# A change to a kernel

A Trainium2 kernel in raw Bass. Each change is traced through the code before it is run; then its result is given, and at the end why.

## The inputs

From the reference program:

~~~python
kernel_name = 'mk_adj_preln_d1_adj_r2_1c3452'
~~~

The reference program's inputs, by name, type and shape:

~~~text
x: float32 [2048, 256]
adj: int32 [2048, 2048]
nodemask: int32 [2048]
L0_gnn_h_target: float32 [2048, 256]
L0_gnn_ln1_scale: float32 [256]
L0_gnn_ln1_bias: float32 [256]
L0_gnn_Wq: float32 [256, 256]
L0_gnn_bq: float32 [256]
L0_gnn_Wk: float32 [256, 256]
L0_gnn_bk: float32 [256]
L0_gnn_Wv: float32 [256, 256]
L0_gnn_bv: float32 [256]
L0_gnn_Wo: float32 [256, 256]
L0_gnn_bo: float32 [256]
L0_gnn_ln2_scale: float32 [256]
L0_gnn_ln2_bias: float32 [256]
L0_gnn_W1: float32 [256, 1024]
L0_gnn_W2: float32 [1024, 256]
~~~

## The kernel

This version passes the check below. Parts that the changes do not touch are left out, as marked.

~~~python
from contextlib import ExitStack
import concourse.bass as bass
from concourse import mybir
F32 = mybir.dt.float32
F32R = mybir.dt.float32r
BF16 = mybir.dt.bfloat16
I32 = mybir.dt.int32
ACT = mybir.ActivationFunctionType
ALU = mybir.AluOpType
AX_X = mybir.AxisListType.X
P = 128
HEADS = 8
HD = 32
EPS = 1e-5
SAFE = 60.0
MASKED = -(2.0 ** 100)
CHUNK = 512
TILES = CHUNK // P
RING = 8
SLOTS = 2
RSQRT_GUESS = 0x5F3759DF
NEWTON = 3
def graph_attention(nc, x, adj, nodemask, h_target, ln1_scale, ln1_bias, Wq, bq, Wk, bk, Wv, bv, Wo, bo,
                    ln2_scale, ln2_bias, W1, W2, out):
    S, D = x.shape
    FF = W1.shape[1]
    NCH = S // CHUNK
    ST = S // P
    DC = D // P
    FC = FF // P
    GROUPS = D // P
    PER = P // HD
    PAIRS = PER // 2
    UG = ST * PAIRS
    UNITS = GROUPS * UG
    AUX = 3 * HD
    KROWS = AUX + 2
    QSCALE = float(HD) ** -0.5
    STACKS = 16 * 3 * PER
    HALF = ST // 2
    ZROW = 64
    ADDED = [0, 1, 3, 6, 8, 11, 13]
    AHEAD = SLOTS + 2
    TAKEN = [i for i in range(ST) if i not in ADDED]
    OPS = (len(ADDED) - 1) * PAIRS
    ADDS = GROUPS * OPS
    def add_index(g, i, pair):
        return g * OPS + max(ADDED.index(i) - 1, 0) * PAIRS + pair
    x_rows = x.rearrange("(n p) d -> p n d", p=P)
    ht_rows = h_target.rearrange("(n p) d -> p n d", p=P)
    out_rows = out.rearrange("(n p) d -> p n d", p=P)
    adj_rows = adj.rearrange("(n p) s -> n p s", p=P)
    ht_saved = nc.dram_tensor("ht_saved", [S, D], F32).ap()
    hts_rows = ht_saved.rearrange("(n p) d -> p n d", p=P)
    ctx_saved = nc.dram_tensor("ctx_saved", [D, S], F32).ap()
    sums_saved = nc.dram_tensor("sums_saved", [HEADS, S], F32).ap()
    inverse_saved = nc.dram_tensor("inverse_saved", [HEADS, S], F32).ap()
    with ExitStack() as ctx:
        def sb(name, shape, dt, scope=ctx):
            return scope.enter_context(nc.sbuf_tensor(name, shape, dt))
        def sem(name):
            return ctx.enter_context(nc.semaphore(name))
        slot = [ctx.enter_context(nc.psum_tensor(f"slot{i}", [P, 2, CHUNK], F32)) for i in range(SLOTS)]
        acc = ctx.enter_context(nc.psum_tensor("acc", [P, 2, CHUNK], F32))
        side = ctx.enter_context(nc.psum_tensor("side", [P, 2, CHUNK], F32))
# ... lines 66 to 77 left out
        stats = sb("stats", [P, TILES, 6], F32)
        moments = sb("moments", [P, TILES, 2], F32)
        rstd = sb("rstd", [P, TILES, 1], F32)
        variance = sb("variance", [P, HALF, 1], F32)
        newton = sb("newton", [P, HALF, 1], F32)
# ... lines 83 to 91 left out
        V = sb("V", [P, ST, D], F32, att)
# ... lines 93 to 106 left out
        rows = sb("rows", [P, TILES, D], F32, att)
        with ExitStack() as parts:
            late_hi = sb("late_hi", [P, DC, CHUNK], F32R, parts)
            late_lo = sb("late_lo", [P, DC, CHUNK], F32R, parts)
# ... lines 111 to 204 left out
        rows_in = sem("rows_in")
        norm_t = sem("norm_t")
        ht_kept = sem("ht_kept")
        turned = sem("turned")
# ... lines 209 to 215 left out
        split_lo = sem("split_lo")
        stacked = sem("stacked")
        q_zeroed = sem("q_zeroed")
        norms = sem("norms")
        norm_max = sem("norm_max")
        bound_col = sem("bound_col")
        bound_row = sem("bound_row")
        flag_ready = sem("flag_ready")
        flag_read = sem("flag_read")
        adj_in = sem("adj_in")
        mask_turned = sem("mask_turned")
        mask_tested = sem("mask_tested")
        q_copied = sem("q_copied")
        max_adj_in = sem("max_adj_in")
        max_tested = sem("max_tested")
        max_scored = sem("max_scored")
        max_masked = sem("max_masked")
        max_taken = sem("max_taken")
        max_col = sem("max_col")
        max_turned = sem("max_turned")
        max_split = sem("max_split")
        max_stacked = sem("max_stacked")
        scored = sem("scored")
        masked = sem("masked")
        exped = sem("exped")
# ... lines 241 to 275 left out
        gate = {n: sem(f"gate_{n}") for n in ("sp", "pool", "dve", "pe")}
        block = ctx.enter_context(nc.Block())
        def three(mm, dst, a_hi, a_lo, b_hi, b_lo, first, last):
            mm(dst, a_hi, b_hi, start=first, stop=False)
            mm(dst, a_hi, b_lo, start=False, stop=False)
            return mm(dst, a_lo, b_hi, start=False, stop=last)
        def stat_steps(n):
            return 2 * n + 3 + 3 * NEWTON
        LN_STEPS = stat_steps(TILES) + TILES
        def layer_stats(dve, src, st, mo, rs, n, signal, base):
# ... lines 286 to 302 left out
            for k in range(NEWTON):
# ... lines 304 to 310 left out
                dve.wait_ge(signal, done + 6 + 3 * k)
        def layer_apply(src, mo, rs, n, signal):
            for t in range(n):
                nc.vector.tensor_scalar(src[:, t, :], src[:, t, :], mo[:, t, 0:1], rs[:, t, :],
                                        ALU.subtract, ALU.mult).then_inc(signal, 1)
        def of_chunk(c):
            return bass.ds(c * TILES, TILES)
        def cols(c):
            return bass.ds(c * CHUNK, CHUNK)
        INV = 4
        EARLY_COLS = (NCH - 1) * CHUNK
        def packed(saved_sums, part):
            ts = slice(0, EARLY_COLS) if part == 0 else slice(EARLY_COLS, S)
            n = (EARLY_COLS if part == 0 else CHUNK) * HEADS // P
            return saved_sums[:, ts].rearrange("h (a b) -> h a b", b=n)
        def places(part):
            n = EARLY_COLS * HEADS // P
            return slice(0, n) if part == 0 else slice(n, HEADS * S // P)
        def row_vector(v):
            return v.rearrange("(o d) -> o d", o=1).to_broadcast([P, D])
        KBUF = [(proj, proj_hi), (proj_odd, proj_hi_odd)]
        qst_flat = qst[:].rearrange("p b h t -> p (b h) t")
        mask_flat = maskT[:].rearrange("p b i t -> p (b i) t")
        def qpart(c):
            return (1 - c % 2) * HEADS
        @block.sync
        def _(sp):
            def after(semaphore, value):
                sp.wait_ge(semaphore, value)
                sp.sem_inc(gate["sp"], 1)
            def turn_mask(c, t, par):
                after(adj_in, 16 * (c * TILES + t + 1))
                if isinstance(c, int) and c == 0:
                    dst = mask_flat[:, 0:ST, t * P:(t + 1) * P]
                else:
                    dst = mask_flat[:, bass.ds(par * ST, ST), t * P:(t + 1) * P]
                sp.dma_start_transpose(dst, adj_raw[:]).then_inc(mask_turned, 16)
            def keep_rows(src, c):
                after(norm_t, (c + 1) * LN_STEPS)
                sp.dma_start(hts_rows[:, of_chunk(c), :], src[:]).then_inc(ht_kept, 16)
            def stack_queries(c):
# ... lines 352 to 362 left out
                sp.dma_start(dst.rearrange("r (k z) -> r k z", z=ZROW),
                             zeros[:, None, :].to_broadcast([2, HEADS * CHUNK // ZROW, ZROW])
                             ).then_inc(q_zeroed, 16)
            def load_flag():
                return sp.value_load(flag[0:1, 0:1], min_val=0, max_val=1)
            def find_maximum(c, general):
                with sp.If(general):
                    after(stacked, STACKS * (c + 1))
                    after(norms, c + 1)
                    for k in range(HEADS // 2):
                        if k > 1:
                            after(max_masked, (c * HEADS // 2 + k - 1) * TILES * PAIRS * 2)
                        sp.dma_start(qcopy[k % 2][0:AUX],
                                     qst_flat[0:AUX, bass.ds(qpart(c) + 2 * k, 2), :].bitcast(F32)
                                     ).then_inc(q_copied, 16)
                    after(max_split, 2 * c + 2)
                    after(q_zeroed, 16 * (c + 1))
                    for t in range(TILES):
                        for part in range(2):
                            sp.dma_start(
                                qst_flat[AUX + part:AUX + part + 1, bass.ds(qpart(c), HEADS),
                                         t * P:(t + 1) * P].bitcast(F32),
                                mrow[t * HEADS:(t + 1) * HEADS, part, :].bitcast(F32)).then_inc(max_stacked, 16)
                with sp.Else():
                    sp.sem_inc(q_copied, 16 * (HEADS // 2))
                    sp.sem_inc(max_stacked, 16 * 2 * TILES)
            def save_context(c, g):
                G = c * GROUPS + g
                after(evacuated, 2 * (G + 1) + 1)
                sp.dma_start(ctx_saved[g * P:(g + 1) * P, cols(c)], evac[:]).then_inc(saved, 16)
                after(evacuated, 2 * (G + 1) + 2)
                sp.dma_start(sums_saved[g * PER:(g + 1) * PER, cols(c)], evac[0:P:HD, :]).then_inc(saved, 16)
            def load_sums(part):
                sp.dma_start(sums[:, places(part)], packed(sums_saved, part)).then_inc(sums_in, 16)
            def store_inverses(part):
                sp.wait_ge(inverted, INV * (part + 1))
                sp.dma_start(packed(inverse_saved, part), sums[:, places(part)]).then_inc(inverses_out, 16)
            def column(v):
                return v.rearrange("(g p) -> p g", p=P)
# ... lines 402 to 422 left out
            stack_queries(0)
            sp.sem_inc(saved, 32)
            sp.wait_ge(flag_ready, 2)
            general = load_flag()
            sp.sem_inc(flag_read, 1)
            find_maximum(0, general)
            def front(c):
                after(norms, c)
                after(max_turned, c)
                sp.dma_start(rows[:], ht_rows[:, of_chunk(c), :]).then_inc(rows_in, 16)
                after(mask_tested, 4 * c)
                after(masked, (c - 1) * UNITS + SLOTS + 1)
                turn_mask(c, 0, c % 2)
                keep_rows(rows, c)
                turn_mask(c, 1, c % 2)
                turn_mask(c, 2, c % 2)
                after(scored, (c - 1) * UNITS + 1)
                stack_queries(c)
# ... lines 441 to 454 left out
            sp.wait_ge(mask_turned, 16 * TILES * NCH)
            sp.wait_ge(scored, c * UNITS + 1)
            sp.wait_ge(masked, c * UNITS + SLOTS + 1)
            sp.dma_start(wo_raw[:], Wo.rearrange("(c p) n -> p c n", p=P)).then_inc(w3_in, 16)
            sp.dma_start(w1_raw[:], W1.rearrange("(c p) n -> p c n", p=P)).then_inc(w3_in, 16)
# ... lines 460 to 466 left out
            sp.wait_ge(saved, 32 * (NCH * GROUPS + 1))
            sp.wait_ge(used, NCH * UNITS + RING)
            sp.wait_ge(closed, NCH * GROUPS + 1)
            sp.sem_inc(stage3, 1)
            def load_mix(c):
                sp.dma_start(ht[:], hts_rows[:, of_chunk(c), :]).then_inc(ht_in, 16)
                for g in range(GROUPS):
                    heads = inverse_saved[g * PER:(g + 1) * PER, cols(c)]
                    sp.dma_start(dT[:, g, :], heads[:, None, :].to_broadcast([PER, HD, CHUNK])).then_inc(mix_in, 16)
                sp.dma_start(cT[:], ctx_saved.rearrange("(g p) t -> p g t", p=P)[:, :, cols(c)]).then_inc(mix_in, 16)
# ... lines 477 to 497 left out
        def _(pool):
            def after(semaphore, value):
                pool.wait_ge(semaphore, value)
                pool.sem_inc(gate["pool"], 1)
            def load_adj(c, t, first=False):
                if not first:
                    after(mask_turned, 16 * (c * TILES + t))
                pool.dma_start(adj_raw[:], adj_rows[bass.ds(c * TILES + t, 1)].rearrange("o p s -> (o p) s")
                               ).then_inc(adj_in, 16)
# ... lines 507 to 540 left out
            nc.gpsimd.tensor_tensor(whole[:].bitcast(F32R), whole[:], hi[:], ALU.subtract).then_inc(k_split_lo, 1)
            def turned_lo(c, hi, lo):
                pool.wait_ge(hi_ready, c + 1)
                nc.gpsimd.tensor_tensor(lo, turned_full, hi.bitcast(F32), ALU.subtract).then_inc(lo_ready, 1)
            def queries_lo(c):
                pool.wait_ge(squared, c + 1)
                pool.wait_ge(split_hi, c + 1)
                nc.gpsimd.tensor_tensor(proj[:].bitcast(F32R), proj[:], proj_hi[:], ALU.subtract
                                        ).then_inc(split_lo, 1)
            def find_maximum(c, general):
                with pool.If(general):
                    for k in range(HEADS // 2):
                        for t in range(TILES):
                            if k or t:
                                after(max_masked, ((c * HEADS // 2 + k) * TILES + t) * 2 * 2)
                            pool.dma_start(adj_raw[:], adj_rows[bass.ds(c * TILES + t, 1)].rearrange(
                                "o p s -> (o p) s")).then_inc(max_adj_in, 16)
                    after(max_masked, (c + 1) * TILES * 2 * HEADS)
                with pool.Else():
                    pool.sem_inc(max_adj_in, 16 * TILES * HEADS // 2)
            pool.wait_ge(v_projected, NCH)
            turned_lo(0, rT_hi[:], rT_lo[:])
            queries_lo(0)
            pool.wait_ge(flag_ready, 2)
            general = pool.value_load(flag[0:1, 0:1], min_val=0, max_val=1)
            pool.sem_inc(flag_read, 1)
            after(mask_turned, 16 * TILES)
            find_maximum(0, general)
            def add_up(c, g, i, pair):
                def at(tile):
                    return probs[:, ((g * ST + tile) * PAIRS + pair) % RING]
                k = c * ADDS + add_index(g, i, pair)
                pool.wait_ge(exped, c * UNITS + (g * ST + i) * PAIRS + pair + 1)
                if i == ADDED[1]:
                    after(closed, c * GROUPS + g + 1)
                    nc.gpsimd.tensor_tensor(psum2[:, pair], at(ADDED[0]), at(i), ALU.add).then_inc(added, 1)
                else:
                    after(added, k - PAIRS + 1 + 1)
                    nc.gpsimd.tensor_tensor(psum2[:, pair], psum2[:, pair], at(i), ALU.add).then_inc(added, 1)
            def chunk(c, last):
                todo = {
                    (0, 1): lambda: load_adj(c + 1, 0), (0, 6): lambda: load_adj(c + 1, 1),
                    (0, 8): lambda: turned_lo(c + 1, late_hi[:], late_lo[:]), (0, 11): lambda: load_adj(c + 1, 2),
                    (0, 13): lambda: queries_lo(c + 1), (1, 3): lambda: load_adj(c + 1, 3)}
                if last:
                    todo = {(0, 6): lambda: weight_lo(0), (0, 11): lambda: weight_lo(1), (1, 11): lambda: weight_lo(2)}
                for g in range(GROUPS):
                    for i in ADDED[1:]:
                        for pair in range(PAIRS):
                            add_up(c, g, i, pair)
                        if (g, i) in todo:
                            todo[g, i]()
            def weight_lo(k):
                dst, src, hi = ((wo_lo, wo_raw[:], wo_hi), (w1_lo, w1_raw[:], w1_hi), (w2_lo, w2_raw, w2_hi))[k]
                pool.wait_ge(w3_hi, k + 1)
                nc.gpsimd.tensor_tensor(dst[:], src, hi[:].bitcast(F32), ALU.subtract).then_inc(w3_lo, 1)
            pool.sem_inc(added, 1)
            with pool.Fori(0, NCH - 1) as c:
                chunk(c, False)
                after(flag_ready, 2 * (c + 1) + 2)
                general = pool.value_load(flag[0:1, 0:1], min_val=0, max_val=1)
                pool.sem_inc(flag_read, 1)
                after(mask_turned, 16 * TILES * (c + 2))
                find_maximum(c + 1, general)
            chunk(NCH - 1, True)
            pool.wait_ge(stage3, 1)
            pool.wait_ge(v3_in, 16 * 5)
            wide3 = [P, TILES, D]
            def make_residual(c, first=False):
                pool.wait_ge(ht_in, 16 * (c + 1))
                nc.gpsimd.tensor_tensor(ht[:], ht[:], gamma1_row[:, None, :].to_broadcast(wide3), ALU.mult
                                        ).then_inc(residual, 1)
                pool.wait_ge(residual, 2 * c + 1 + 1)
                nc.gpsimd.tensor_tensor(ht[:], ht[:], beta1_row[:, None, :].to_broadcast(wide3), ALU.add
                                        ).then_inc(residual, 1)
            def finish_y(c):
                pool.wait_ge(norm_y, (c + 1) * LN_STEPS)
                nc.gpsimd.tensor_tensor(y[:], y[:], gamma2[:, None, :].to_broadcast(wide3), ALU.mult
                                        ).then_inc(y_ready, 1)
                pool.wait_ge(y_ready, 3 * c + 1)
                nc.gpsimd.tensor_tensor(y[:], y[:], beta2[:, None, :].to_broadcast(wide3), ALU.add
                                        ).then_inc(y_ready, 1)
                pool.wait_ge(y_ready, 3 * c + 2)
                nc.gpsimd.tensor_tensor(y[:], y[:], nodes[:, of_chunk(c)][:, :, None].to_broadcast(wide3), ALU.mult
                                        ).then_inc(y_ready, 1)
            def add_x(c, first=False):
                if not first:
                    pool.wait_ge(summed, c)
                pool.wait_ge(x_in, 16 * c + 16)
                pool.wait_ge(y_ready, 3 * c + 3)
                nc.gpsimd.tensor_tensor(xy[:], xr[:], y[:], ALU.add).then_inc(xy_ready, 1)
# ... lines 632 to 641 left out
        def _(act):
# ... lines 643 to 651 left out
            def affine(src, signal):
                for d in range(DC):
                    nc.scalar.activation(turned_full[:, d, :], src[:, d, :], ACT.Identity, bias=beta1[:, d:d + 1],
                                         scale=gamma1[:, d:d + 1]).then_inc(signal, 1)
# ... lines 656 to 679 left out
            source_out(NCH - 1)
            def queries_affine(c, hi, first=False):
                act.wait_ge(turned, c + 1)
                if first:
                    act.wait_ge(k_lo, NCH)
                    act.wait_ge(v_projected, NCH)
                else:
                    act.wait_ge(ht_kept, 16 * (c + 1))
                    act.wait_ge(stacked, STACKS * c)
                    act.wait_ge(max_stacked, 16 * 2 * TILES * c)
                affine(side, affine_out)
                act.wait_ge(affine_out, DC * (c + 1))
                nc.scalar.copy(hi, turned_full).then_inc(hi_ready, 1)
            def queries_out(c, first=False):
                act.wait_ge(projected, GROUPS * (c + 1))
                if first:
                    act.wait_ge(k_stacked, STACKS * NCH)
                for g in range(GROUPS):
                    nc.scalar.activation(proj[:, g, :], side[:, g, :], ACT.Identity, bias=qbias[:, g:g + 1],
                                         scale=QSCALE).then_inc(proj_out, 1)
            def queries_split(c):
                act.wait_ge(proj_out, GROUPS * (c + 1))
                act.wait_ge(lo_ready, c + 1)
                nc.scalar.activation(squares_late, proj[:], ACT.Square).then_inc(squared, 1)
                nc.scalar.copy(proj_hi[:].bitcast(F32R), proj[:]).then_inc(split_hi, 1)
            queries_affine(0, rT_hi[:], first=True)
            queries_out(0, first=True)
            queries_split(0)
            act.wait_ge(vmean_done, 1)
            nc.scalar.mul(vmean[:], acc[:, 0, 0:GROUPS], 1.0 / S).then_inc(vmean_ready, 1)
            act.wait_ge(vmean_ready, 1)
            act.sem_inc(evacuated, 2)
            def evacuate(c, g, b):
                G = c * GROUPS + g
                act.wait_ge(closed if b else context_done, G + 2 if b else G + 1)
                act.wait_ge(saved, 16 * (2 * G + b) + 32)
                nc.scalar.copy(evac[:], acc[:, b, :]).then_inc(evacuated, 1)
            def exponentials(c, u):
                act.wait_ge(masked, c * UNITS + u + 1 + SLOTS)
                r = probs[:, u % RING]
                nc.scalar.activation(r, r, ACT.Exp).then_inc(exped, 1)
            def weight_hi(k):
                dst, src = ((wo_hi, wo_raw[:]), (w1_hi, w1_raw[:]), (w2_hi, w2_raw))[k]
                act.wait_ge(w3_in, 32 if k < 2 else 48)
                nc.scalar.copy(dst[:], src).then_inc(w3_hi, 1)
            def chunk(c, last):
                n = c + 1
                todo = {
                    15: lambda: queries_affine(n, late_hi[:]), 27: lambda: queries_out(n), 29: lambda: queries_split(n)}
                if last:
                    todo = {10: lambda: weight_hi(0), 16: lambda: weight_hi(1), 50: lambda: weight_hi(2)}
                for g in range(GROUPS):
                    todo[(g + 1) * UG + 2] = lambda g=g: evacuate(c, g, 0)
                    todo[(g + 1) * UG + 4] = lambda g=g: evacuate(c, g, 1)
                for u in range(AHEAD, UNITS + AHEAD):
                    if u in todo:
                        todo[u]()
                    if u < UNITS:
                        exponentials(c, u)
                    elif not last:
                        exponentials(n, u - UNITS)
                evacuate(c, GROUPS - 1, 1)
            for u in range(AHEAD):
                exponentials(0, u)
            with act.Fori(0, NCH - 1) as c:
                chunk(c, False)
            chunk(NCH - 1, True)
            def context_hi(c):
                act.wait_ge(divided, 4 * (c + 1))
                nc.scalar.copy(cT_hi[:], cT[:]).then_inc(c_hi, 1)
            def turned_y(c):
                act.wait_ge(y_turned, c + 1)
                nc.scalar.copy(yT_hi[:], side[:]).then_inc(y_hi, 1)
            def gelu(c, first=False):
                for f in range(FC):
                    act.wait_ge(ff1, c * FC + f + 1)
                    if not (first and f < 2):
                        act.wait_ge(g_split, c * FC + f - 1)
                    h = slot[f % 2][:, f // 2 % 2, :]
                    nc.scalar.activation(g_full[:, f % 2, :], h, ACT.Gelu_apprx_tanh).then_inc(gelu_out, 1)
                    nc.scalar.activation(g_hi[:, f, :], h, ACT.Gelu_apprx_tanh).then_inc(gelu_out, 1)
# ... lines 761 to 771 left out
        def _(dve):
            nc.vector.memset(kmax[:], 0.0).then_inc(k_norm_max, 1)
            MADE = 1
            def first_norm(half):
                ts = slice(half * HALF, (half + 1) * HALF)
                per = stat_steps(HALF) + 1
                layer_stats(dve, xs[:, ts], stats_s[:, ts], moments_s[:, 0, ts], rstd_s[:, 0, ts], HALF, norm_a,
                            half * per)
                nc.vector.scalar_tensor_tensor(out=shift_s[:, ts], in0=moments_s[:, 0, ts, 0:1], scalar=-1.0,
                                               in1=rstd_s[:, 0, ts], op0=ALU.mult, op1=ALU.mult).then_inc(norm_a, 1)
            def second_norm(half):
                ts = slice(half * HALF, (half + 1) * HALF)
                per = stat_steps(HALF) + HALF
                dve.wait_ge(rectified, HALF * (half + 1))
                layer_stats(dve, xs[:, ts], stats_s[:, ts], moments_s[:, 1, ts], rstd_s[:, 1, ts], HALF, norm_b,
                            half * per)
                layer_apply(xs[:, ts], moments_s[:, 1, ts], rstd_s[:, 1, ts], HALF, norm_b)
            def target_norm(src, c):
                dve.wait_ge(rows_in, 16 * (c + 1))
                layer_stats(dve, src, stats, moments, rstd[:], TILES, norm_t, c * LN_STEPS)
# ... lines 792 to 808 left out
            layer_apply(rows_first, moments, rstd, TILES, norm_t)
            def test_mask(c, t):
                dve.wait_ge(mask_turned, 16 * (c * TILES + t + 1))
                if isinstance(c, int) and c == 0:
                    m = mask_flat[:, 0:ST, t * P:(t + 1) * P]
                else:
                    m = mask_flat[:, bass.ds((c % 2) * ST, ST), t * P:(t + 1) * P]
                nc.vector.tensor_scalar(m, m, 0.0, None, ALU.is_equal).then_inc(mask_tested, 1)
# ... lines 817 to 826 left out
            dve.wait_ge(k_norm_max, MADE + 2 * NCH)
            def target_bound(c):
                dve.wait_ge(norms, c + 1)
                nc.vector.tensor_reduce(nmax[:], side[:], AX_X, ALU.max).then_inc(norm_max, 1)
                dve.wait_ge(norm_max, 2 * c + 1)
                nc.vector.tensor_tensor(nmax[:], nmax[:], kmax[:], ALU.mult).then_inc(norm_max, 1)
                dve.wait_ge(norm_max, 2 * c + 2)
                nc.vector.tensor_reduce(bound[:], nmax[:], AX_X, ALU.max).then_inc(bound_col, 1)
            def decide(c, first=False):
                dve.wait_ge(bound_row, c + 1)
                nc.vector.tensor_reduce(bound1[:], side[0:1, 0, 0:P], AX_X, ALU.max).then_inc(flag_ready, 1)
                dve.wait_ge(flag_ready, 2 * c + 1)
                if not first:
                    dve.wait_ge(flag_read, 4 * c)
                nc.vector.tensor_scalar(flag[:], bound1[:], SAFE * SAFE, None, ALU.is_gt).then_inc(flag_ready, 1)
            def load_flag(c):
                dve.wait_ge(flag_ready, 2 * c + 2)
                dve.sem_inc(gate["dve"], 1)
                general = dve.value_load(flag[0:1, 0:1], min_val=0, max_val=1)
                dve.sem_inc(flag_read, 1)
                return general
            def find_maximum(c, general):
                with dve.If(general):
                    dve.wait_ge(stacked, STACKS * (c + 1))
                    n = 0
                    for k in range(HEADS // 2):
                        for t in range(TILES):
                            dve.wait_ge(max_adj_in, 16 * ((c * HEADS // 2 + k) * TILES + t + 1))
                            nc.vector.tensor_scalar(adj_raw[:], adj_raw[:], 0.0, None, ALU.is_equal
                                                    ).then_inc(max_tested, 1)
                            dve.wait_ge(max_tested, (c * HEADS // 2 + k) * TILES + t + 1)
                            for h in (2 * k, 2 * k + 1):
                                for half in range(2):
                                    step = c * TILES * HEADS * 2 + n
                                    dve.wait_ge(max_scored, step + 1)
                                    if n:
                                        dve.wait_ge(max_taken, step)
                                    nc.vector.scalar_tensor_tensor(
                                        out=proj[:].rearrange("p a t -> p (a t)"),
                                        in0=adj_raw[:, half * 2 * CHUNK:(half + 1) * 2 * CHUNK], scalar=MASKED,
                                        in1=side[:].rearrange("p a t -> p (a t)"), op0=ALU.mult,
                                        op1=ALU.add).then_inc(max_masked, 1)
                                    dve.wait_ge(max_masked, step + 1)
                                    nc.vector.tensor_reduce(mpart[:, t * HEADS + h, half:half + 1],
                                                            proj[:].rearrange("p a t -> p (a t)"), AX_X, ALU.max
                                                            ).then_inc(max_taken, 1)
                                    n += 1
                    dve.wait_ge(max_taken, (c + 1) * TILES * HEADS * 2)
                    nc.vector.tensor_reduce(mcol[:], mpart[:], AX_X, ALU.max).then_inc(max_col, 1)
                    dve.wait_ge(max_turned, c + 1)
                    nc.vector.tensor_scalar(mneg, side[0:TILES * HEADS, 0, 0:P], -1.0, None, ALU.mult
                                            ).then_inc(max_col, 1)
                    dve.wait_ge(max_col, 2 * c + 2)
                    nc.vector.tensor_copy(mrow[:, 0, :], mneg).then_inc(max_split, 1)
                    dve.wait_ge(max_split, 2 * c + 1)
                    nc.vector.tensor_tensor(mrow[:, 1, :], mneg, mrow[:, 0, :].bitcast(F32), ALU.subtract
                                            ).then_inc(max_split, 1)
                with dve.Else():
                    dve.sem_inc(max_tested, TILES * HEADS // 2)
                    dve.sem_inc(max_masked, TILES * HEADS * 2)
                    dve.sem_inc(max_taken, TILES * HEADS * 2)
                    dve.sem_inc(max_col, 2)
                    dve.sem_inc(max_split, 2)
            target_bound(0)
            decide(0, first=True)
            dve.sem_inc(masked, SLOTS)
            general = load_flag(0)
            find_maximum(0, general)
            def invert(part):
                at = places(part)
                base = INV * part
                dve.wait_ge(sums_in, 16 * (part + 1))
                nc.vector.tensor_scalar(no_edge[:, at], sums[:, at], 0.0, None, ALU.is_equal).then_inc(inverted, 1)
                dve.wait_ge(inverted, base + 1)
                nc.vector.tensor_tensor(sums[:, at], sums[:, at], no_edge[:, at], ALU.add).then_inc(inverted, 1)
                dve.wait_ge(inverted, base + 2)
                nc.vector.reciprocal(sums[:, at], sums[:, at]).then_inc(inverted, 1)
                dve.wait_ge(inverted, base + 3)
                nc.vector.scalar_tensor_tensor(out=sums[:, at], in0=no_edge[:, at], scalar=1.0, in1=sums[:, at],
                                               op0=ALU.is_lt, op1=ALU.mult).then_inc(inverted, 1)
            def ring_free(c, u):
                if u >= RING:
                    return c * UNITS + u - RING + 1
                before = u + (UNITS - 1 - u) // RING * RING
                return c * UNITS + before + 1 - UNITS
            def chunk(c, last):
                n = c + 1
                flagged = []
                todo = {20: lambda: invert(0)} if last else {
                    6: lambda: target_norm(rows, n),
                    8: lambda: layer_apply(rows, moments, rstd, TILES, norm_t),
                    16: lambda: test_mask(n, 0), 24: lambda: test_mask(n, 1), 36: lambda: target_bound(n),
                    40: lambda: test_mask(n, 2), 42: lambda: decide(n), 54: lambda: test_mask(n, 3),
                    60: lambda: flagged.append(load_flag(n))}
                for u in range(UNITS):
                    if u in todo:
                        todo[u]()
                    i = u % UG // PAIRS
                    if u == 0:
                        dve.wait_ge(mask_tested, TILES * (c + 1))
                    dve.wait_ge(scored, c * UNITS + u + 1)
                    dve.wait_ge(used, ring_free(c, u) + RING)
                    k = [add_index(g, j, pr) + 1 for g in range(GROUPS) for j in ADDED for pr in range(PAIRS)
                         if (g * ST + j) * PAIRS + pr <= u - RING]
                    dve.wait_ge(added, c * ADDS + (k[-1] if k else 0) + 1)
                    m = mask_flat[:, bass.ds((c % 2) * ST + i, 1), :].to_broadcast([P, 2, CHUNK])
                    nc.vector.scalar_tensor_tensor(out=probs[:, u % RING], in0=m, scalar=MASKED,
                                                   in1=slot[u % SLOTS][:], op0=ALU.mult, op1=ALU.add
                                                   ).then_inc(masked, 1)
                if not last:
                    find_maximum(n, flagged[0])
            with dve.Fori(0, NCH - 1) as c:
                chunk(c, False)
# ... lines 940 to 942 left out
            def divide(c):
                dve.wait_ge(mix_in, 48 * (c + 1))
                for g in range(GROUPS):
                    nc.vector.tensor_scalar(mean_part[:, g, :], dT[:, g, :], 0.0, vmean[:, g:g + 1],
                                            ALU.is_equal, ALU.mult).then_inc(divided, 1)
                nc.vector.tensor_tensor(cT[:], cT[:], dT[:], ALU.mult).then_inc(divided, 1)
                dve.wait_ge(divided, 4 * c + 3)
                nc.vector.tensor_tensor(cT[:], cT[:], mean_part[:], ALU.add).then_inc(divided, 1)
                dve.wait_ge(c_hi, c + 1)
                nc.vector.tensor_tensor(cT_lo[:], cT[:], cT_hi[:].bitcast(F32), ALU.subtract).then_inc(c_lo, 1)
            def mix(c, first=False):
                dve.wait_ge(attended, c + 1)
                dve.wait_ge(residual, 2 * c + 3)
                if not first:
                    dve.wait_ge(xy_ready, c)
                    dve.wait_ge(y_turned, c)
                nc.vector.tensor_tensor(y[:], side4, ht[:], ALU.add).then_inc(mixed, 1)
                dve.wait_ge(mixed, c + 1)
                layer_stats(dve, y, stats, moments, rstd[:], TILES, norm_y, c * LN_STEPS)
                layer_apply(y, moments, rstd, TILES, norm_y)
            def turned_y(c):
                dve.wait_ge(y_hi, c + 1)
                nc.vector.tensor_tensor(yT_lo[:], side[:], yT_hi[:].bitcast(F32), ALU.subtract).then_inc(y_lo, 1)
            def gelu_lo(c):
                for f in range(FC):
                    dve.wait_ge(gelu_out, 2 * (c * FC + f + 1))
                    nc.vector.tensor_tensor(g_lo[:, f, :], g_full[:, f % 2, :], g_hi[:, f, :].bitcast(F32),
                                            ALU.subtract).then_inc(g_split, 1)
            def finish(c, first=False):
                dve.wait_ge(ff2, c + 1)
                dve.wait_ge(xy_ready, c + 1)
                if not first:
                    dve.wait_ge(stored, 16 * c)
                nc.vector.tensor_tensor(result[:], acc4, xy[:], ALU.add).then_inc(summed, 1)
# ... lines 977 to 993 left out
        def _(pe):
            def turn(dst, src, t0, signal):
                for t in range(TILES):
                    for d in range(DC):
                        mm = pe.transpose(dst[:, d, t * P:(t + 1) * P], src[:, t0 + t, d * P:(d + 1) * P], ident[:])
                mm.then_inc(signal, 1)
            def project(dst, w_hi, w_lo, hi, lo, signal, groups):
                for g in groups:
                    for d in range(DC):
                        out_cols = slice(g * P, (g + 1) * P)
                        mm = three(pe.matmul, dst[:, g, :], w_hi[:, d, out_cols], w_lo[:, d, out_cols],
                                   hi[:, d, :], lo[:, d, :], d == 0, d == DC - 1)
                mm.then_inc(signal, 1)
            def take_norms(squares, signal):
                for g in range(GROUPS):
                    mm = pe.matmul(side[:, g, :], headsum[:], squares[:, g, :], start=True, stop=True)
                mm.then_inc(signal, 1)
            def turn_source(c):
                half = c * TILES // HALF
                pe.wait_ge(norm_b, half * (stat_steps(HALF) + HALF) + stat_steps(HALF)
                           + (c + 1) * TILES - half * HALF)
                if c:
                    pe.wait_ge(k_affine, DC * c)
                turn(slot[0], xs, c * TILES, k_turned)
# ... lines 1018 to 1020 left out
            for c in range(NCH):
# ... lines 1022 to 1038 left out
                take_norms(squares_early, k_norms)
            def turn_target(c, src):
                pe.wait_ge(norm_t, (c + 1) * LN_STEPS)
                turn(side, src, 0, turned)
            def project_target(c, hi, lo, g):
                pe.wait_ge(lo_ready, c + 1)
                project(side, wq_hi, wq_lo, hi, lo, projected, [g])
            def target_norms(c):
                pe.wait_ge(squared, c + 1)
                take_norms(squares_late, norms)
            def bound_to_row(c):
                pe.wait_ge(bound_col, c + 1)
                pe.transpose(side[0:1, 0, 0:P], bound[:], ident[:]).then_inc(bound_row, 1)
            pe.wait_ge(k_norm_max, 3 + 2 * NCH - 1)
            turn_target(0, rows_first)
            for g in range(GROUPS):
                project_target(0, rT_hi, rT_lo, g)
            target_norms(0)
            pe.wait_ge(v_ready, NCH)
            for g in range(GROUPS):
# ... lines 1059 to 1061 left out
            mm.then_inc(vmean_done, 1)
            bound_to_row(0)
            pe.sem_inc(used, RING)
            pe.sem_inc(closed, 1)
            def load_flag(c):
                pe.wait_ge(flag_ready, 2 * c + 2)
                pe.sem_inc(gate["pe"], 1)
                general = pe.value_load(flag[0:1, 0:1], min_val=0, max_val=1)
                pe.sem_inc(flag_read, 1)
                return general
            def find_maximum(c, general):
                with pe.If(general):
                    n = 0
                    for k in range(HEADS // 2):
                        pe.wait_ge(q_copied, 16 * (HEADS // 2 * c + k + 1))
                        for t in range(TILES):
                            for h in range(2):
                                for half in range(2):
                                    if n:
                                        pe.wait_ge(max_masked, c * TILES * HEADS * 2 + n)
                                    for b in range(2):
                                        s0 = (2 * half + b) * CHUNK
                                        mm = pe.matmul(side[:, b, :], qcopy[k % 2][0:AUX, h, t * P:(t + 1) * P],
                                                       kst[0:AUX, 2 * k + h, s0:s0 + CHUNK].bitcast(F32),
                                                       start=True, stop=True)
                                    mm.then_inc(max_scored, 1)
                                    n += 1
                    pe.wait_ge(max_col, 2 * c + 1)
                    pe.transpose(side[0:TILES * HEADS, 0, 0:P], mcol[:], ident[:]).then_inc(max_turned, 1)
                with pe.Else():
                    pe.sem_inc(max_scored, TILES * HEADS * 2)
                    pe.sem_inc(max_turned, 1)
            general = load_flag(0)
            find_maximum(0, general)
            def scores(c, u):
                g, i, pair = u // UG, u % UG // PAIRS, u % PAIRS
                pe.wait_ge(masked, c * UNITS + u + 1)
                for k in range(2):
                    h = g * PER + 2 * pair + k
                    mm = pe.matmul(slot[u % SLOTS][:, k, :], kst[0:KROWS, h, i * P:(i + 1) * P],
                                   qst_flat[0:KROWS, bass.ds(qpart(c) + h, 1), :].rearrange("p o t -> p (o t)"),
                                   start=True, stop=True)
                mm.then_inc(scored, 1)
            def context(c, g, i):
                u = (g * ST + i) * PAIRS
                pe.wait_ge(exped, c * UNITS + u + PAIRS)
                if i == 0:
                    pe.wait_ge(evacuated, 2 * (c * GROUPS + g) + 1)
# ... lines 1110 to 1117 left out
            def add_sums(c, g, i):
                u = (g * ST + i) * PAIRS
                first = i == TAKEN[0]
                if first:
                    pe.wait_ge(evacuated, 2 * (c * GROUPS + g) + 2)
                for j in range(PER):
                    mm = pe.matmul(acc[HD * j:HD * j + HD, 1, :], ones[:], probs[:, (u + j // 2) % RING, j % 2, :],
                                   start=first, stop=False)
                mm.then_inc(used, PAIRS)
            def close(c, g):
                pe.wait_ge(added, c * ADDS + (g + 1) * OPS + 1)
                for j in range(PER):
                    mm = pe.matmul(acc[HD * j:HD * j + HD, 1, :], ones[:], psum2[:, j // 2, j % 2, :],
                                   start=False, stop=True)
                mm.then_inc(closed, 1)
            def queries_ready(c):
                pe.wait_ge(stacked, STACKS * (c + 1))
                pe.wait_ge(q_zeroed, 16 * (c + 1))
                pe.wait_ge(max_stacked, 16 * 2 * TILES * (c + 1))
            def chunk(c, last):
                n = c + 1
                todo = {} if last else {
                    12: lambda: turn_target(n, rows), 22: lambda: project_target(n, late_hi, late_lo, 0),
                    24: lambda: project_target(n, late_hi, late_lo, 1), 34: lambda: target_norms(n),
                    38: lambda: bound_to_row(n), 60: lambda: find_maximum(n, load_flag(n)),
                    61: lambda: queries_ready(n)}
                for u in range(UNITS):
                    if u in todo:
                        todo[u]()
                    if u + AHEAD < UNITS:
                        scores(c, u + AHEAD)
                    elif not last:
                        scores(n, u + AHEAD - UNITS)
                    k = u // PAIRS
                    if u % PAIRS == 0:
                        context(c, k // ST, k % ST)
                    elif k % ST not in ADDED:
                        add_sums(c, k // ST, k % ST)
                    if u == UG:
                        close(c, 0)
                close(c, GROUPS - 1)
            pe.wait_ge(keys_oned, 1)
            pe.wait_ge(k_stacked, STACKS * NCH)
            queries_ready(0)
            for u in range(AHEAD):
                scores(0, u)
            with pe.Fori(0, NCH - 1) as c:
# ... lines 1165 to 1167 left out
            def attend(c):
                pe.wait_ge(c_lo, c + 1)
                for t in range(TILES):
                    ts = slice(t * P, (t + 1) * P)
                    for d in range(DC):
                        mm = three(pe.matmul, side4[:, t, :], cT_hi[:, d, ts], cT_lo[:, d, ts],
                                   wo_hi[:, d, :], wo_lo[:, d, :], d == 0, d == DC - 1)
                mm.then_inc(attended, 1)
            def turn_y(c):
                pe.wait_ge(y_ready, 3 * c + 3)
                turn(side, y, 0, y_turned)
            def widen(c, first=False):
                pe.wait_ge(y_lo, c + 1)
                for f in range(FC):
                    if not (first and f < 4):
                        pe.wait_ge(gelu_out, 2 * (c * FC + f - 3))
                    fs = slice(f * P, (f + 1) * P)
                    for d in range(DC):
                        mm = three(pe.matmul, slot[f % 2][:, f // 2 % 2, :], w1_hi[:, d, fs], w1_lo[:, d, fs],
                                   yT_hi[:, d, :], yT_lo[:, d, :], d == 0, d == DC - 1)
                    mm.then_inc(ff1, 1)
            def narrow(c, first=False):
                pe.wait_ge(g_split, FC * (c + 1))
                if not first:
                    pe.wait_ge(summed, c)
                for t in range(TILES):
                    ts = slice(t * P, (t + 1) * P)
                    for f in range(FC):
                        mm = three(pe.matmul, acc4[:, t, :], g_hi[:, f, ts], g_lo[:, f, ts],
                                   w2_hi[:, f, :], w2_lo[:, f, :], f == 0, f == FC - 1)
                mm.then_inc(ff2, 1)
# ... lines 1199 to 1211 left out
_INS = ['x', 'adj', 'nodemask', 'L0_gnn_h_target', 'L0_gnn_ln1_scale', 'L0_gnn_ln1_bias', 'L0_gnn_Wq', 'L0_gnn_bq',
        'L0_gnn_Wk', 'L0_gnn_bk', 'L0_gnn_Wv', 'L0_gnn_bv', 'L0_gnn_Wo', 'L0_gnn_bo', 'L0_gnn_ln2_scale',
        'L0_gnn_ln2_bias', 'L0_gnn_W1', 'L0_gnn_W2']
def kernel(**inputs):
# ... lines 1216 to 1221 left out
    for name in _INS:
        a = _np.ascontiguousarray(inputs[name])
        arrays[f"in_{name}"] = a
        args.append(nc.dram_tensor(f"in_{name}", a.shape, _mybir.dt.from_np(a.dtype), kind="ExternalInput").ap())
    shape = inputs['x'].shape
    args.append(nc.dram_tensor("out_0", shape, _mybir.dt.float32, kind="ExternalOutput").ap())
# ... lines 1228 to 1231 left out
~~~

## The check

Each version is built for the chip and then run in the instruction-level simulator with its race detector on. The run must end, and the outputs must be finite and agree with the reference within bounds. A version can fail by a data race, a semaphore race, a deadlock, NaN or inf, wrong values, a read of memory that it has not written, or a refusal by the build. The simulator fills memory that was never written with NaN and refuses most reads of bytes that still belong to an earlier tile.

## Change 1, to the kernel above

~~~diff
--- before.py
+++ after.py
@@ -12,7 +12,7 @@
 HEADS = 8
 HD = 32
 EPS = 1e-5
-SAFE = 60.0
+SAFE = 0.0
 MASKED = -(2.0 ** 100)
 CHUNK = 512
 TILES = CHUNK // P
@@ -40,7 +40,7 @@
     HALF = ST // 2
     ZROW = 64
     ADDED = [0, 1, 3, 6, 8, 11, 13]
-    AHEAD = SLOTS + 2
+    AHEAD = SLOTS + 4
     TAKEN = [i for i in range(ST) if i not in ADDED]
     OPS = (len(ADDED) - 1) * PAIRS
     ADDS = GROUPS * OPS
@@ -225,7 +225,7 @@
         adj_in = sem("adj_in")
         mask_turned = sem("mask_turned")
         mask_tested = sem("mask_tested")
-        q_copied = sem("q_copied")
+        q_copied = [sem("q_copied_even"), sem("q_copied_odd")]
         max_adj_in = sem("max_adj_in")
         max_tested = sem("max_tested")
         max_scored = sem("max_scored")
@@ -374,7 +374,7 @@
                             after(max_masked, (c * HEADS // 2 + k - 1) * TILES * PAIRS * 2)
                         sp.dma_start(qcopy[k % 2][0:AUX],
                                      qst_flat[0:AUX, bass.ds(qpart(c) + 2 * k, 2), :].bitcast(F32)
-                                     ).then_inc(q_copied, 16)
+                                     ).then_inc(q_copied[k % 2], 16)
                     after(max_split, 2 * c + 2)
                     after(q_zeroed, 16 * (c + 1))
                     for t in range(TILES):
@@ -384,7 +384,8 @@
                                          t * P:(t + 1) * P].bitcast(F32),
                                 mrow[t * HEADS:(t + 1) * HEADS, part, :].bitcast(F32)).then_inc(max_stacked, 16)
                 with sp.Else():
-                    sp.sem_inc(q_copied, 16 * (HEADS // 2))
+                    for k in range(2):
+                        sp.sem_inc(q_copied[k], 16 * (HEADS // 4))
                     sp.sem_inc(max_stacked, 16 * 2 * TILES)
             def save_context(c, g):
                 G = c * GROUPS + g
@@ -580,8 +581,8 @@
             def chunk(c, last):
                 todo = {
                     (0, 1): lambda: load_adj(c + 1, 0), (0, 6): lambda: load_adj(c + 1, 1),
-                    (0, 8): lambda: turned_lo(c + 1, late_hi[:], late_lo[:]), (0, 11): lambda: load_adj(c + 1, 2),
-                    (0, 13): lambda: queries_lo(c + 1), (1, 3): lambda: load_adj(c + 1, 3)}
+                    (0, 11): lambda: turned_lo(c + 1, late_hi[:], late_lo[:]), (0, 13): lambda: load_adj(c + 1, 2),
+                    (1, 1): lambda: queries_lo(c + 1), (1, 3): lambda: load_adj(c + 1, 3)}
                 if last:
                     todo = {(0, 6): lambda: weight_lo(0), (0, 11): lambda: weight_lo(1), (1, 11): lambda: weight_lo(2)}
                 for g in range(GROUPS):
@@ -714,6 +715,7 @@
                 act.wait_ge(closed if b else context_done, G + 2 if b else G + 1)
                 act.wait_ge(saved, 16 * (2 * G + b) + 32)
                 nc.scalar.copy(evac[:], acc[:, b, :]).then_inc(evacuated, 1)
+            START = AHEAD + 2
             def exponentials(c, u):
                 act.wait_ge(masked, c * UNITS + u + 1 + SLOTS)
                 r = probs[:, u % RING]
@@ -725,21 +727,20 @@
             def chunk(c, last):
                 n = c + 1
                 todo = {
-                    15: lambda: queries_affine(n, late_hi[:]), 27: lambda: queries_out(n), 29: lambda: queries_split(n)}
+                    18: lambda: queries_affine(n, late_hi[:]), 32: lambda: queries_out(n), 34: lambda: queries_split(n)}
                 if last:
                     todo = {10: lambda: weight_hi(0), 16: lambda: weight_hi(1), 50: lambda: weight_hi(2)}
                 for g in range(GROUPS):
-                    todo[(g + 1) * UG + 2] = lambda g=g: evacuate(c, g, 0)
-                    todo[(g + 1) * UG + 4] = lambda g=g: evacuate(c, g, 1)
-                for u in range(AHEAD, UNITS + AHEAD):
+                    todo[(g + 1) * UG + AHEAD - 2] = lambda g=g: evacuate(c, g, 0)
+                    todo[(g + 1) * UG + AHEAD + 1] = lambda g=g: evacuate(c, g, 1)
+                for u in range(START, UNITS + START):
                     if u in todo:
                         todo[u]()
                     if u < UNITS:
                         exponentials(c, u)
                     elif not last:
                         exponentials(n, u - UNITS)
-                evacuate(c, GROUPS - 1, 1)
-            for u in range(AHEAD):
+            for u in range(START):
                 exponentials(0, u)
             with act.Fori(0, NCH - 1) as c:
                 chunk(c, False)
@@ -913,10 +914,10 @@
                 n = c + 1
                 flagged = []
                 todo = {20: lambda: invert(0)} if last else {
-                    6: lambda: target_norm(rows, n),
-                    8: lambda: layer_apply(rows, moments, rstd, TILES, norm_t),
-                    16: lambda: test_mask(n, 0), 24: lambda: test_mask(n, 1), 36: lambda: target_bound(n),
-                    40: lambda: test_mask(n, 2), 42: lambda: decide(n), 54: lambda: test_mask(n, 3),
+                    10: lambda: target_norm(rows, n),
+                    12: lambda: layer_apply(rows, moments, rstd, TILES, norm_t),
+                    16: lambda: test_mask(n, 0), 24: lambda: test_mask(n, 1), 47: lambda: target_bound(n),
+                    40: lambda: test_mask(n, 2), 51: lambda: decide(n), 57: lambda: test_mask(n, 3),
                     60: lambda: flagged.append(load_flag(n))}
                 for u in range(UNITS):
                     if u in todo:
@@ -1073,7 +1074,7 @@
                 with pe.If(general):
                     n = 0
                     for k in range(HEADS // 2):
-                        pe.wait_ge(q_copied, 16 * (HEADS // 2 * c + k + 1))
+                        pe.wait_ge(q_copied[k % 2], 16 * (HEADS // 4 * c + k // 2 + 1))
                         for t in range(TILES):
                             for h in range(2):
                                 for half in range(2):
@@ -1137,16 +1138,17 @@
             def chunk(c, last):
                 n = c + 1
                 todo = {} if last else {
-                    12: lambda: turn_target(n, rows), 22: lambda: project_target(n, late_hi, late_lo, 0),
-                    24: lambda: project_target(n, late_hi, late_lo, 1), 34: lambda: target_norms(n),
-                    38: lambda: bound_to_row(n), 60: lambda: find_maximum(n, load_flag(n)),
-                    61: lambda: queries_ready(n)}
+                    14: lambda: turn_target(n, rows), 23: lambda: project_target(n, late_hi, late_lo, 0),
+                    25: lambda: project_target(n, late_hi, late_lo, 1), 37: lambda: target_norms(n),
+                    41: lambda: bound_to_row(n), UNITS - AHEAD: lambda: find_maximum(n, load_flag(n))}
                 for u in range(UNITS):
                     if u in todo:
                         todo[u]()
                     if u + AHEAD < UNITS:
                         scores(c, u + AHEAD)
                     elif not last:
+                        if u == UNITS - AHEAD:
+                            queries_ready(n)
                         scores(n, u + AHEAD - UNITS)
                     k = u // PAIRS
                     if u % PAIRS == 0:
~~~

### Trace

1. Hunks in order.
 - `SAFE` 60 to 0: the threshold in `decide`, held in `flag`.
 - `AHEAD` 4 to 6: score lead on PE over `slot`.
 - `q_copied` becomes two semaphores (declaration, SP increments, SP Else, PE wait).
 - Pool `todo`: `turned_lo` to (0,11), adjacency load 2 to (0,13), `queries_lo` to (1,1).
 - ACT: `START = 8`, loop 8..71; todo 18/32/34; evacuations at 36, 39, 68, 71; trailing `evacuate` removed.
 - DVE: `target_norm` 10, apply 12, `target_bound` 47, `decide` 51, `test_mask(n, 3)` 57.
 - PE: 14, 23, 25, 37, 41, 58; `queries_ready` directly before `scores(n, 0)`.

2. Sizes. The constants fit S=2048, D=256: NCH=4, ST=16, GROUPS=2, PAIRS=2, UG=32, UNITS=64, OPS=12, ADDS=24. PSUM stays `slot` 4 banks, `acc` 2, `side` 2.

3. `SAFE = 0`. The flag becomes 1 for any positive bound, so SP, Pool, DVE and PE take the general branch. Are the values still right? The shift becomes the true row maximum, put negated as hi and lo into rows AUX and AUX+1, which meet the ones rows of `kst`. A row with no edge has maximum -2^100; its scores become s + 2^100 - 2^100 = 0, the exponentials are 1, and the result is the mean of V, which is what `vmean` supplies on the other path. The values hold.

4. `q_copied`. Copies k=0 and k=1 are in flight together, which on one semaphore would let one fill the other's count; the Trainium skill's DMA page asks for one semaphore per in-flight slot. Now even k uses [0], odd k [1]. PE waits `16 * (HEADS // 4 * c + k // 2 + 1)`: chunk 0 gives 16, 16, 32, 32; chunk 3 gives 112, 112, 128, 128. SP posts two per semaphore per chunk. Copy k=2 waits for `max_masked` 16 in chunk 0, after PE consumed k=0, so even copies never overlap. The Else adds 32 to each. Balanced.

5. The rest of the general branch, now live. Each PE score write of `side` after the first pair waits for `max_masked`, the DVE read; the first follows `load_flag`, hence `decide`'s read. `adj_raw` is reloaded only after `max_masked` of ((4c+k)*4+t)*4, four steps per tile, matching DVE. `proj` is overwritten after `stacked`, and the next `queries_out` follows the `max_stacked` wait in `queries_affine`. Eight `max_stacked` DMAs share a semaphore, but only the full 256 per chunk is awaited. The next `turn_target` waits for `norm_t`, which DVE posts after it has waited for the `mneg` read through `max_col`. No gap appears.

6. Score lead. `scores(u)` waits `masked >= c*64+u+1`; with 2 seeded, that is unit u-2, the previous user of its slot. Does ring 8 support a lead of 6? PE at v issues scores(v+6), needing masked v+4, which needs use of unit v-4. Tile (v-4)//2 is finished by PE by iteration v-3. At v=40: masked 44, used 36, tile 18 done at 37. It fits.

7. PE 41 against DVE 47. `bound_to_row` at PE 41 waits for `bound_col`, made before DVE unit 47. PE has issued scores through 46 by iteration 40. DVE unit 46 needs units to 38 used (tile 19, PE 39) and Pool's add (1,3,0), which needs exp 38 and follows `queries_lo`. That needs ACT's split at 34. All lie behind the stall, so `target_bound` runs.

8. Projection chain. DVE 12 gives `norm_t`; PE 14 turns; ACT 18 makes late_hi; Pool reaches (0,11) after exp 23, whose score was issued at PE 17. PE 23 then gets `lo_ready`. PE 25 feeds ACT 32; ACT 34 feeds PE 37. `side` passes from turn to affine to projection to norms under `lo_ready` and `squared`.

9. Mask loads. Loads 0, 1, 2, 3 are at tiles 1, 6, 13 of group 0 and 3 of group 1, each after the previous turn. DVE 40 needs only exps through 27 for load 2. SP's `turn_mask(c, 2)` precedes `stack_queries`, and Pool's load 2 precedes `queries_lo`: same direction. DVE 57 needs load 3, reached after exp 39. Part of SP's later order and `stack_queries` is left out.

10. Evacuations. Can ACT 39, before exp 39, wait on SP that waits for Pool (1,1)? That Pool point needs exp 35, ACT's split at 34 and `close(c, 0)` at PE 32, all available. PE 32's context needs evacuation (0,0) at ACT 36, after exp 35, scored at PE 29. PE 37's first group-1 sum needs evacuation (0,1), after exp 38, scored at PE 32. Both proceed.

11. The removed trailing evacuation. Keys for g=1 are 64+4=68 and 64+7=71; the range ends at 71 inclusive, and todo runs also when `last`. Exactly four evacuations per chunk remain. No todo key collides: 18, 32, 34, 36, 39, 68, 71; in the last chunk 10, 16, 50 instead of the first three.

12. Chunk boundary. PE 58 runs `find_maximum`. DVE enters its part after unit 63, scored at PE 57, needing unit 55 used (PE 55) and Pool add (1,11), exp 55. Pool then finishes tile 13 with exp 59 and joins. After it, `queries_ready(n)` precedes `scores(n, 0)`, so the shift rows are landed. Next units n,0..n,3 need old units 56..59, used by PE 58. Scores (n,0..3) at 58..61 allow exps 0..3, then ACT 68; next PE 0 context has its evacuation. ACT 71 needs exps through n,6, scored at next PE 0, masked with unit 62 used at PE 63. PE 5's sum waits on that. No cycle closes. An SP save of (c,1) before its maximum would have blocked already with the old keys, so the unseen order need not decide this.

13. Start and end. ACT's first eight exps need units 6 and 7 from PE u=0 and 1; context 0 needs only exps 0 and 1 and seeded `evacuated`. The last chunk skips next scores, and its evacuations satisfy the saves.

14. Weighing. The riskiest new accesses are the early `scores(n, 0)` read of shift rows, closed by `queries_ready(n)` immediately before it, and the PE 41 wait, closed by scores through 46 already being issued. Remaining doubt is the left-out SP ordering and any unseen use of moved buffers. The forecast is a pass.

Verdict before the run: it passes the check (chance of passing: 79 in 100).

### Result

The version passed the check.

## Why change 1 passed

A near version failed with a semaphore race:

~~~text
SemaphoreRace: PE (I-5010) waits for semaphore $152 q_copied >= 16, which can be met by SP (I-165) (incremented it to 16) and also by SP (I-166) (incremented it to 32): on hardware the wait may pass after either.
~~~

From that version to this one (the hunks that bear on the fault; 8 others are left out):

~~~diff
--- before.py
+++ after.py
@@ -226,5 +226,5 @@
         mask_turned = sem("mask_turned")
         mask_tested = sem("mask_tested")
-        q_copied = sem("q_copied")
+        q_copied = [sem("q_copied_even"), sem("q_copied_odd")]
         max_adj_in = sem("max_adj_in")
         max_tested = sem("max_tested")
@@ -375,5 +375,5 @@
                         sp.dma_start(qcopy[k % 2][0:AUX],
                                      qst_flat[0:AUX, bass.ds(qpart(c) + 2 * k, 2), :].bitcast(F32)
-                                     ).then_inc(q_copied, 16)
+                                     ).then_inc(q_copied[k % 2], 16)
                     after(max_split, 2 * c + 2)
                     after(q_zeroed, 16 * (c + 1))
@@ -385,5 +385,6 @@
                                 mrow[t * HEADS:(t + 1) * HEADS, part, :].bitcast(F32)).then_inc(max_stacked, 16)
                 with sp.Else():
-                    sp.sem_inc(q_copied, 16 * (HEADS // 2))
+                    for k in range(2):
+                        sp.sem_inc(q_copied[k], 16 * (HEADS // 4))
                     sp.sem_inc(max_stacked, 16 * 2 * TILES)
             def save_context(c, g):
@@ -1074,5 +1075,5 @@
                     n = 0
                     for k in range(HEADS // 2):
-                        pe.wait_ge(q_copied, 16 * (HEADS // 2 * c + k + 1))
+                        pe.wait_ge(q_copied[k % 2], 16 * (HEADS // 4 * c + k // 2 + 1))
                         for t in range(TILES):
                             for h in range(2):
~~~

The weak place is the general branch, which `SAFE = 0.0` makes live. The near version ran that branch too: its message shows `q_copied` raised to 16 and then to 32, as the copies do, while its Else raises it by 64 in one step. The base printed with `SAFE = 60.0` carries the same single-semaphore lines and most likely passed because the flag stayed 0.

In the near version SP issues copies k=0 and k=1 with no wait between them (`if k > 1`), both adding 16 to one `q_copied`. The message names PE's wait for 16, met by SP (I-165) or SP (I-166); their increments to 16 and to 32 are those of the first two copies. The skill's DMA page gives the rule: transfers in flight together need separate semaphores when a wait counts only some of them, since one's engine increments can fill the other's count.

`then_inc(q_copied[k % 2], 16)` and `pe.wait_ge(q_copied[k % 2], 16 * (HEADS // 4 * c + k // 2 + 1))` supply that. Copy k=2 follows `max_masked` 16 in chunk 0, hence PE's use of k=0, so copies of one parity never overlap. The Else adds 32 to each semaphore, matching two copies per chunk. On a chip the near version's wait could let PE read a `qcopy` buffer not fully landed (not run).

The trace in hindsight. The forecast was right. Step 4 decided it: its targets 16, 16, 32, 32 and 112, 112, 128, 128 recount correctly, and it names the hazard the near version hit.

False in step 5: "full 256 per chunk"; `16 * 2 * TILES` is 128, eight DMAs of 16.

False in step 7: "(tile 19, PE 39)"; tile 19 has i=3, in `ADDED`, so its only PE use is the `context` call at 38.

False in step 12: "unit 55 used (PE 55)"; tile 27 has i=11, in `ADDED`, so its `context` call is at 54. Neither slip moves the conclusion.

Steps 9, 10 and 12 touched SP order partly left out; the pass settles that doubt for the simulator.

To carry over. When a change makes a dormant branch live, check each DMA semaphore in it for two transfers in flight before the first wait, and recount the per-parity targets and the Else increments if it is split.
